# Rework of the prologue: layernorm schedule, router-logit layout in PSUM, and the split of the Winograd input transform between VectorE and GpSimd

A Trainium2 kernel in raw Bass for eight cores, reviewed for correctness before it was run.

## The reference

~~~python
import numpy as np
import jax
import jax.numpy as jnp
def _softmax(x, axis=-1):
    return jax.nn.softmax(x, axis=axis)
def _gelu(x):
    return jax.nn.gelu(x, approximate=True)
def _silu(x):
    return jax.nn.silu(x)
def _sigmoid(x):
    return jax.nn.sigmoid(x)
def _layernorm(x, axis=-1, eps=1e-5):
    m = jnp.mean(x, axis=axis, keepdims=True)
    v = jnp.var(x, axis=axis, keepdims=True)
    return (x - m) / jnp.sqrt(v + eps)
def _scatter_add(tgt, idx, src, axis=0):
    return tgt.at[idx].add(src)
def _segment_sum(src, seg, n):
    return jax.ops.segment_sum(src, seg, n)
kernel_name = 'mk_recurrent_d1_jaxref_4096_7d1c74'
def setup_inputs(seed: int = 0):
    np.random.seed(seed)
    _w = jnp.asarray
    def _L0_attn_setup():
        import jax, jax.numpy as jnp
        import numpy as np
        from jax import lax
        BLOCK_LEN = 128
        NEG_INF = -1000000000.0
        key = jax.random.key(seed)
        ks = jax.random.split(key, 8)
        N, L, Dm = (2, 8192, 4096)
        W, H, dh = (1024, 16, 64)
        s = lambda fan: 1.0 / np.sqrt(fan)
        return {'inputs': jax.random.normal(ks[0], (N, L, Dm), jnp.float32), 'conv_w': jax.random.normal(ks[1], (3, Dm, 3 * W), jnp.float32) * s(3 * Dm), 'conv_b': jnp.zeros((3 * W,), jnp.float32), 'wq': jax.random.normal(ks[2], (W, H, dh), jnp.float32) * s(W), 'bq': jnp.zeros((H, dh), jnp.float32), 'wk': jax.random.normal(ks[3], (W, H, dh), jnp.float32) * s(W), 'bk': jnp.zeros((H, dh), jnp.float32), 'wv': jax.random.normal(ks[4], (W, H, dh), jnp.float32) * s(W), 'bv': jnp.zeros((H, dh), jnp.float32), 'wo': jax.random.normal(ks[5], (H, dh, W), jnp.float32) * s(H * dh), 'bo': jnp.zeros((W,), jnp.float32), 'proj_w': jax.random.normal(ks[6], (W, Dm), jnp.float32) * s(W), 'proj_b': jnp.zeros((Dm,), jnp.float32)}
    _L0_attn_in = _L0_attn_setup()
    def _L0_ffn_setup():
        import jax, jax.numpy as jnp
        import numpy as np
        K_TOP = 8
        key = jax.random.key(seed)
        k1, k2, k3 = jax.random.split(key, 3)
        B, S, H, E = (4, 4096, 4096, 64)
        hidden_states = jax.random.normal(k1, (B, S, H), dtype=jnp.float32)
        router_weight = jax.random.normal(k2, (E, H), dtype=jnp.float32)
        router_bias = jnp.zeros((E,), dtype=jnp.float32)
        expert_bias = jax.random.normal(k3, (E, H), dtype=jnp.float32) * 0.1
        return {'hidden_states': hidden_states, 'router_weight': router_weight, 'router_bias': router_bias, 'expert_bias': expert_bias}
    _L0_ffn_in = _L0_ffn_setup()
    _d = {
        "L0_attn_inputs": _L0_attn_in["inputs"],
        "L0_attn_conv_w": _L0_attn_in["conv_w"],
        "L0_attn_conv_b": _L0_attn_in["conv_b"],
        "L0_attn_wq": _L0_attn_in["wq"],
        "L0_attn_bq": _L0_attn_in["bq"],
        "L0_attn_wk": _L0_attn_in["wk"],
        "L0_attn_bk": _L0_attn_in["bk"],
        "L0_attn_wv": _L0_attn_in["wv"],
        "L0_attn_bv": _L0_attn_in["bv"],
        "L0_attn_wo": _L0_attn_in["wo"],
        "L0_attn_bo": _L0_attn_in["bo"],
        "L0_attn_proj_w": _L0_attn_in["proj_w"],
        "L0_attn_proj_b": _L0_attn_in["proj_b"],
        "L0_ffn_router_weight": _L0_ffn_in["router_weight"],
        "L0_ffn_router_bias": _L0_ffn_in["router_bias"],
        "L0_ffn_expert_bias": _L0_ffn_in["expert_bias"],
    }
    _x0 = _d["L0_attn_inputs"]
    _d["L0_attn_inputs"] = jax.random.normal(jax.random.fold_in(jax.random.key(seed), 1), (2, 4096, 4096), dtype=_x0.dtype)
    del _x0
    return _d
def reference(L0_attn_inputs, L0_attn_conv_w, L0_attn_conv_b, L0_attn_wq, L0_attn_bq, L0_attn_wk, L0_attn_bk, L0_attn_wv, L0_attn_bv, L0_attn_wo, L0_attn_bo, L0_attn_proj_w, L0_attn_proj_b, L0_ffn_router_weight, L0_ffn_router_bias, L0_ffn_expert_bias):
    def _L0_attn_ref(inputs, conv_w, conv_b, wq, bq, wk, bk, wv, bv, wo, bo, proj_w, proj_b):
        import jax, jax.numpy as jnp
        import numpy as np
        from jax import lax
        BLOCK_LEN = 128
        NEG_INF = -1000000000.0
        N, L, Dm = inputs.shape
        x = lax.conv_general_dilated(inputs, conv_w, window_strides=(1,), padding='SAME', dimension_numbers=('NWC', 'WIO', 'NWC')) + conv_b
        q, k, v = jnp.split(x, 3, axis=-1)
        W_ = q.shape[-1]
        nb = L // BLOCK_LEN
        q = q.reshape(N * nb, BLOCK_LEN, W_)
        k = k.reshape(N * nb, BLOCK_LEN, W_)
        v = v.reshape(N * nb, BLOCK_LEN, W_)
        dh = wq.shape[-1]
        qh = jnp.einsum('btd,dhe->bthe', q, wq) + bq
        kh = jnp.einsum('btd,dhe->bthe', k, wk) + bk
        vh = jnp.einsum('btd,dhe->bthe', v, wv) + bv
        scale = 1.0 / jnp.sqrt(jnp.asarray(dh, qh.dtype))
        scores = jnp.einsum('bqhe,bkhe->bhqk', qh * scale, kh)
        causal = jnp.tril(jnp.ones((BLOCK_LEN, BLOCK_LEN), bool))
        scores = jnp.where(causal, scores, NEG_INF)
        p = jax.nn.softmax(scores, axis=-1)
        o = jnp.einsum('bhqk,bkhe->bqhe', p, vh)
        o = jnp.einsum('bqhe,hed->bqd', o, wo) + bo
        o = o.reshape(N, L, W_)
        return o @ proj_w + proj_b
    def _L0_ffn_ref(hidden_states, router_weight, router_bias, expert_bias):
        import jax, jax.numpy as jnp
        import numpy as np
        K_TOP = 8
        B, S, H = hidden_states.shape
        E = router_weight.shape[0]
        T = B * S
        flat = hidden_states.reshape(T, H)
        logits = jnp.einsum('th,eh->te', flat, router_weight) + router_bias
        scores = jax.nn.softmax(logits, axis=-1)
        topk_w, topk_idx = jax.lax.top_k(scores, K_TOP)
        w_sum = topk_w.sum(axis=-1, keepdims=True)
        w_dense = jnp.zeros((T, E), dtype=scores.dtype).at[jnp.arange(T)[:, None], topk_idx].add(topk_w)
        bias_mix = jnp.einsum('te,eh->th', w_dense, expert_bias)
        out = flat * w_sum + bias_mix
        return out.reshape(B, S, H)
    x = L0_attn_inputs
    xn = _layernorm(x, axis=-1)
    s = _L0_attn_ref(xn, L0_attn_conv_w, L0_attn_conv_b, L0_attn_wq, L0_attn_bq, L0_attn_wk, L0_attn_bk, L0_attn_wv, L0_attn_bv, L0_attn_wo, L0_attn_bo, L0_attn_proj_w, L0_attn_proj_b)
    g = _silu(_L0_ffn_ref(xn, L0_ffn_router_weight, L0_ffn_router_bias, L0_ffn_expert_bias))
    x = x + s * g
    return x
~~~

## The kernel before

This version passed the check below.

~~~python
import contextlib
import numpy as np
import concourse.bass as bass
import concourse.mybir as mybir
from concourse.bass_utils import run_bass_kernel_spmd
F32 = mybir.dt.float32
BF16 = mybir.dt.bfloat16
AF = mybir.ActivationFunctionType
ALU = mybir.AluOpType
AX = mybir.AxisListType
D = 4096
NCH = 32
EPS = 1e-5
NF = 3
NU = 3
LOOK = 2
UNITS = 8
B_V = 0
B_F = 131072
B_U = B_F + NF * 6144
B_CV = B_U + NU * 4096
CVR = 9
B_KH = B_CV + CVR * 2048
B_TA = B_KH + 16384
B_TB = B_TA + 2048
B_ST = B_TB + 2048
AL_BYTES = B_ST + 4096
class Sem:
    def __init__(self, es, nc, name):
        self.h = es.enter_context(nc.semaphore(name))
        self.n = 0
class Eng:
    def __init__(self, sem):
        self.sem = sem
        self.ops = []
        self.got = {}
    def wait(self, *toks):
        for t in toks:
            if t is None:
                continue
            s, v = t
            if self.got.get(s.h.name, 0) >= v:
                continue
            self.got[s.h.name] = v
            self.ops.append(lambda e, s=s, v=v: e.wait_ge(s.h, v))
    def do(self, f, *toks, tok=False):
        self.wait(*toks)
        if not tok:
            self.ops.append(f)
            return None
        self.sem.n += 1
        self.ops.append(lambda e: f(e).then_inc(self.sem.h, 1))
        return (self.sem, self.sem.n)
    def dma(self, sem, out, in_, *toks):
        self.wait(*toks)
        sem.n += 16
        self.ops.append(lambda e: e.dma_start(out=out, in_=in_).then_inc(sem.h, 16))
        return (sem, sem.n)
    def run(self, e):
        for f in self.ops:
            f(e)
def build_program():
    nc = bass.Bass("TRN2", target_bir_lowering=False)
    def din(name, shape):
        return nc.dram_tensor(name, shape, F32, kind="ExternalInput").ap()
    d_x = din("x", [8, 128, D])
    d_xe = din("xe", [2, D])
    d_cw = din("cw", [24, 8, 128, 1536])
    d_wq = din("wq", [8, 128, 1024])
    d_wk = din("wk", [8, 128, 1024])
    d_wv = din("wv", [1024, 1024])
    d_wo = din("wo", [1024, 1024])
    d_pw = din("pw", [1024, D])
    d_rw = din("rw", [128, 2048])
    d_eb = din("eb", [64, D])
    d_cb = din("cbT", [128, 24])
    d_bq = din("bqT", [128, 8])
    d_bk = din("bkT", [128, 8])
    d_bv = din("bvT", [128, 8])
    d_bo = din("boT", [128, 8])
    d_pb = din("pb", [32, 128])
    d_rb = din("rbT", [64, 1])
    d_i128 = din("i128", [128, 128])
    d_mask4 = din("mask4", [128, 512])
    d_ones = din("ones2", [2, 128])
    d_out = nc.dram_tensor("out", [8, 128, D], F32, kind="ExternalOutput").ap()
    d_qh = nc.dram_tensor("qhs", [128, 8192], BF16, kind="Internal").ap()
    d_pbs = nc.dram_tensor("pbs", [2, 32, 128], BF16, kind="Internal").ap()
    with contextlib.ExitStack() as es:
        def sb(name, shape, dt):
            return es.enter_context(nc.sbuf_tensor(name, shape, dt))
        t_i128 = sb("tI128", [128, 128], BF16)
        t_i128f = sb("tI128f", [128, 128], F32)
        t_mask4 = sb("tMask4", [128, 512], BF16)
        t_ones = sb("tOnes", [66, 128], BF16)
        t_pb = sb("tPb", [32, 128], F32)
        t_pbh = sb("tPbh", [32, 128], BF16)
        t_pbl = sb("tPbl", [32, 128], BF16)
        t_cbT = sb("tCbT", [128, 24], F32)
        t_bqT = sb("tBqT", [128, 8], F32)
        t_bkT = sb("tBkT", [128, 8], F32)
        t_bvT = sb("tBvT", [128, 8], F32)
        t_boT = sb("tBoT", [128, 8], F32)
        t_rbT = sb("tRbT", [64, 1], F32)
        t_mv = sb("tMv", [128, 18], F32)
        t_sd = sb("tSd", [128, 9], F32)
        t_r = sb("tR", [128, 9], F32)
        t_rh = sb("tRh", [128, 9], F32)
        t_nmh = sb("tNmh", [128, 9], F32)
        t_eps = sb("tEps", [128, 1], F32)
        t_wsum = sb("tWsum", [128, 8], F32)
        t_sc = sb("tSc", [128, 8], F32)
        t_scb = sb("tScb", [128, 8], F32)
        t_wmT = sb("tWmT", [64, 1024], BF16)
        t_edge = sb("tEdge", [128, 64], F32)
        t_nm = sb("tNm", [128, 32], F32)
        t_rs = sb("tRs", [128, 32], F32)
        t_rr = sb("tRr", [128, 32], F32)
        AL = sb("AL", [128, AL_BYTES // 2], BF16)
        PS = es.enter_context(nc.psum_tensor("PS", [128, 4096], F32))
        def bfv(off, cols, parts=128):
            return AL[0:parts, off // 2:off // 2 + cols]
        def f32v(off, cols, parts=128):
            return AL[0:parts, off // 2:off // 2 + 2 * cols].bitcast(F32)
        def bank(b, n=1):
            return PS[:, 512 * b:512 * (b + n)]
        xn = f32v(B_V, 8 * D).rearrange("p (j f) -> p j f", j=8)
        vreg = bfv(B_V, 65536).rearrange("p (j c f) -> p j c f", j=8, c=NCH)
        fsl = [f32v(B_F + 6144 * i, 1536).rearrange("p (t f) -> p t f", t=3) for i in range(NF)]
        fq = [f32v(B_F + 6144 * i, 1024) for i in range(NF)]
        usl = [bfv(B_U + 4096 * i, 2048).rearrange("p (v c f) -> p v c f", v=4, c=4) for i in range(NU)]
        uq = [bfv(B_U + 4096 * i, 1024) for i in range(NU)]
        cvr = [bfv(B_CV + 2048 * i, 1024) for i in range(CVR)]
        kh = bfv(B_KH, 8192).rearrange("p (c t) -> p c t", c=8)
        ta = f32v(B_TA, 512)
        tb = f32v(B_TB, 512)
        stm = [f32v(B_ST + 2048 * i, 512) for i in range(2)]
        xe = f32v(B_F, D, 2)
        rwT = f32v(B_CV, 2048).rearrange("p (c e) -> p c e", c=NCH)
        stats = f32v(B_CV + 8192, 9 * 48)
        esb = [f32v(B_KH + 4160 * i, 516) for i in range(2)]
        osb = [f32v(B_KH + 4160 * i + 2080, 516) for i in range(2)]
        lgT = f32v(B_KH, 1024, 64)
        lgt = f32v(B_KH + 4096, 512)
        t8a = f32v(B_KH + 6144, 64)
        nm8 = f32v(B_KH + 6400, 8)
        rs8 = f32v(B_KH + 6432, 8)
        ts8 = f32v(B_KH + 6464, 8)
        def vslice(c0, n):
            return [vreg[:, j, c0:c0 + n, :].rearrange("p c f -> p (c f)") for j in range(8)]
        wvb = vslice(0, 4)
        wob = vslice(4, 4)
        pwb = vslice(8, 16)
        vh = vslice(24, 4)
        qh = vslice(28, 4)
        oT = wvb
        ao = [bfv(B_CV + 2048 * i, 1024) for i in range(8)]
        p32 = [f32v(B_F + 4096 * i, 1024) for i in range(2)]
        pbf = [bfv(B_F + 8192 + 2048 * i, 1024) for i in range(2)]
        pts = [bfv(B_F + 12288 + 2048 * i, 1024) for i in range(2)]
        ebv = bfv(B_U, D, 64)
        pbhl = AL[64:66, B_U // 2:B_U // 2 + D]
        xg = [f32v(B_F + 4096 * i, 1024) for i in range(4)]
        gw = [f32v(B_KH + 4096 * i, 1024) for i in range(4)]
        sem = {}
        def S(name):
            if name not in sem:
                sem[name] = Sem(es, nc, name)
            return sem[name]
        PE, DV, AC, GP, SY = (Eng(S(n)) for n in ("cPE", "cDV", "cAC", "cGP", "cSY"))
        def mm(out, lhsT, rhs, start, stop, *toks, tok=False, skip=False):
            return PE.do(lambda e: e.matmul(out, lhsT, rhs, start=start, stop=stop,
                                            skip_group_check=skip), *toks, tok=tok)
        def tr(out, in_, ident, *toks, tok=False):
            return PE.do(lambda e: e.transpose(out, in_, ident), *toks, tok=tok)
        def tt(eng, out, a, b, op, *toks, tok=True):
            return eng.do(lambda e: e.tensor_tensor(out, a, b, op), *toks, tok=tok)
        def act(out, in_, func, *toks, bias=0.0, scale=1.0, accum=None, tok=True):
            if accum is None:
                return AC.do(lambda e: e.activation(out, in_, func, bias=bias, scale=scale),
                             *toks, tok=tok)
            return AC.do(lambda e: e.activation(out, in_, func, bias=bias, scale=scale,
                                                accum_out=accum), *toks, tok=tok)
        k_xe = SY.dma(S("sXE"), xe, d_xe)
        k_x = [[SY.dma(S(f"sX{j}{h}"), xn[:, j, 2048 * h:2048 * h + 2048],
                       d_x[j][:, 2048 * h:2048 * h + 2048]) for h in range(2)] for j in range(8)]
        for t, d in ((t_i128f, d_i128), (t_cbT, d_cb), (t_bqT, d_bq), (t_bkT, d_bk),
                     (t_bvT, d_bv), (t_boT, d_bo), (t_rbT, d_rb), (t_pb, d_pb)):
            k_c1 = AC.dma(S("sC1"), t[:], d)
        k_c1 = AC.dma(S("sC1"), rwT.rearrange("p c e -> p (c e)"), d_rw)
        k_c1 = (S("sC1"), S("sC1").n)
        for t, d in ((t_i128[:], d_i128), (t_mask4[:], d_mask4), (t_ones[64:66, :], d_ones)):
            GP.dma(S("sC2"), t, d)
        k_c2 = (S("sC2"), S("sC2").n)
        k_eps = DV.do(lambda e: e.memset(t_eps[:], EPS), tok=True)
        def ln_stats(j, src, rows, loads):
            s0 = 48 * j
            k = None
            for c in range(8):
                k = DV.do(lambda e, c=c: e.bn_stats(stats[rows, s0 + 6 * c:s0 + 6 * c + 6],
                                                    src[rows, 512 * c:512 * c + 512]),
                          loads[c * len(loads) // 8], tok=(c == 7))
            k = DV.do(lambda e: e.bn_aggr(t_mv[rows, 2 * j:2 * j + 2], stats[rows, s0:s0 + 48]),
                      k, tok=True)
            k = act(t_sd[rows, j:j + 1], t_mv[rows, 2 * j + 1:2 * j + 2], AF.Sqrt, k, k_eps,
                    bias=t_eps[rows, :])
            k = DV.do(lambda e: e.reciprocal(t_r[rows, j:j + 1], t_sd[rows, j:j + 1]), k, tok=True)
            k = DV.do(lambda e: e.tensor_scalar(t_rh[rows, j:j + 1], t_r[rows, j:j + 1], 0.5, None,
                                                ALU.mult), k, tok=True)
            return DV.do(lambda e: e.tensor_scalar(t_nmh[rows, j:j + 1], t_mv[rows, 2 * j:2 * j + 1],
                                                   t_rh[rows, j:j + 1], -1.0, ALU.mult, ALU.mult),
                         k, tok=True)
        def ln_apply(j, src, rows, k, n):
            w = D // n
            out = []
            for q in range(n):
                sl = src[rows, w * q:w * q + w]
                out.append(act(sl, sl, AF.Identity, k, bias=t_nmh[rows, j:j + 1],
                               scale=t_rh[rows, j:j + 1]))
            return out
        r2 = slice(0, 2)
        k = ln_stats(8, xe, r2, [k_xe])
        k_xen = ln_apply(8, xe, r2, k, 1)[0]
        ed = PS[:, 0:64].rearrange("p (c s) -> p c s", c=NCH)
        for c in range(NCH):
            k_ed = tr(ed[:, c, :], xe[0:2, 128 * c:128 * c + 128], t_i128f[0:2, 0:2],
                      k_xen, k_c1, tok=(c == NCH - 1))
        k = act(t_pbh[:], t_pb[:], AF.Copy, k_c1)
        k = tt(DV, t_pbl[:], t_pb[:], t_pbh[:], ALU.subtract, k)
        SY.dma(S("sPB"), d_pbs[0], t_pbh[:], k)
        k_pbs = SY.dma(S("sPB"), d_pbs[1], t_pbl[:])
        k_edge = act(t_edge[:], PS[:, 0:64], AF.Identity, k_ed)
        all_r = slice(0, 128)
        k_xn = []
        for j in range(8):
            k = ln_stats(j, xn[:, j, :], all_r, k_x[j])
            k_xn.append(ln_apply(j, xn[:, j, :], all_r, k, 4))
        passes = [("conv", p) for p in range(9)] + [("q", 0)] + \
                 [("conv", p) for p in range(9, 17)] + [("k", 0)] + \
                 [("conv", p) for p in range(17, 24)]
        stream = [(kind, p, g) for kind, p in passes for g in range(UNITS)]
        f_free = [[k_ed] for _ in range(NF)]
        u_free = [None] * NU
        s_free = [None, None]
        u_ready = [None] * len(stream)
        def prep(n):
            if n >= len(stream):
                return
            kind, p, g = stream[n]
            f, u = n % NF, n % NU
            if kind == "conv":
                k = SY.dma(S(f"sF{f}"), fsl[f].rearrange("p t f -> p (t f)"), d_cw[p, g], *f_free[f])
                us = usl[u].rearrange("p v c f -> p v (c f)")
                k1 = act(us[:, 0::3, :], fsl[f][:, 0::2, :], AF.Copy, k, u_free[u], scale=2.0)
                st = stm[n % 2]
                k2 = tt(DV, st, fsl[f][:, 0, :], fsl[f][:, 2, :], ALU.add, k)
                tt(DV, us[:, 1, :], st, fsl[f][:, 1, :], ALU.add, k2, u_free[u], tok=False)
                k3 = tt(DV, us[:, 2, :], st, fsl[f][:, 1, :], ALU.subtract)
                f_free[f] = [k1, k3]
                u_ready[n] = [k1, k3]
            else:
                src = d_wq if kind == "q" else d_wk
                k = SY.dma(S(f"sF{f}"), fq[f], src[g], *f_free[f])
                k1 = DV.do(lambda e: e.tensor_copy(uq[u], fq[f]), k, u_free[u], tok=True)
                f_free[f] = [k1]
                u_ready[n] = [k1]
        drip = []
        def dripped(n):
            for _ in range(n):
                if drip:
                    drip.pop(0)()
        p_lg = PS[0:64, 2048:3072]
        bE, bO = bank(6), bank(7)
        k_ecopy = k_ocopy = None
        k_v = [None] * NCH
        k_rt = [None] * NCH
        k_eo = [None] * NCH
        k_pool = [None] * NCH
        eo_free = [[None], [None]]
        k_pass = {}
        rd = {}
        u_next = 0
        def h2(a):
            return a.rearrange("p (h f) -> p h f", h=2)
        def conv_unit(n, setb, v_toks):
            kind, p, g = stream[n]
            u = n % NU
            PE.wait(*u_ready[n])
            k = None
            for cc in range(4):
                c = 4 * g + cc
                PE.wait(v_toks[c])
                for v in (1, 2, 3, 0):
                    k = mm(h2(bank(setb + v)), usl[u][:, v, cc, :],
                           vreg[:, 2 * v:2 * v + 2, c, :],
                           c == 0, c == NCH - 1, tok=(cc == 3 and v == 0))
            u_free[u] = k
            return k
        PE.wait(k_edge)
        for n in range(LOOK):
            prep(n)
        for st_ in range(NCH + 3):
            c = st_
            if c < NCH:
                i = c % 2
                for j in range(4):
                    k = tr(bE[:, 128 * j:128 * j + 128], xn[:, j, 128 * c:128 * c + 128],
                           t_i128f[:], k_xn[j][c // 8], k_ecopy, tok=(j == 3))
                k_te = k
                for j in range(4):
                    k = tr(bO[:, 128 * j:128 * j + 128], xn[:, 4 + j, 128 * c:128 * c + 128],
                           t_i128f[:], k_xn[4 + j][c // 8], k_ocopy, tok=(j == 3))
                k_to = k
                k_ecopy = act(esb[i][:, 0:512], bE, AF.Copy, k_te, *eo_free[i])
                k_ocopy = act(osb[i][:, 1:513], bO, AF.Copy, k_to)
                GP.do(lambda e, i=i, c=c: e.tensor_copy(esb[i][:, 512:513], t_edge[:, 2 * c + 1:2 * c + 2]),
                      k_edge, *eo_free[i])
                k_p = GP.do(lambda e, i=i, c=c: e.tensor_copy(osb[i][:, 0:1], t_edge[:, 2 * c:2 * c + 1]),
                            tok=True)
                E0, E1 = esb[i][:, 0:512], esb[i][:, 1:513]
                O0, O1 = osb[i][:, 0:512], osb[i][:, 1:513]
                def vout(v):
                    return vreg[:, 2 * v:2 * v + 2, c, :]
                tt(DV, vout(1), h2(E0), h2(O1), ALU.add, k_ecopy, k_ocopy, tok=False)
                tt(DV, vout(2), h2(O1), h2(E0), ALU.subtract, tok=False)
                tt(DV, vout(3), h2(E0), h2(E1), ALU.subtract, k_p, tok=False)
                k_v[c] = tt(DV, vout(0), h2(O0), h2(O1), ALU.subtract)
                k_eo[c] = (k_ecopy, k_ocopy)
            c = st_ - 1
            if 0 <= c < NCH:
                i = c % 2
                mm(p_lg[:, 0:512], rwT[:, c, :], esb[i][:, 0:512], c == 0, c == NCH - 1,
                   k_eo[c][0], k_c1)
                k_rt[c] = mm(p_lg[:, 512:1024], rwT[:, c, :], osb[i][:, 1:513], c == 0, c == NCH - 1,
                             k_eo[c][1], tok=True)
                eo_free[i] = [k_v[c], k_rt[c]]
            c = st_ - 2
            if c >= 0 and c % 4 == 3:
                g = c // 4
                prep(g + LOOK)
                k_pass[0] = conv_unit(g, 0, k_v)
        n_done = UNITS
        k_lg = []
        for h in range(2):
            k_lg.append(DV.do(lambda e, h=h: e.tensor_scalar(
                lgT[:, 512 * h:512 * h + 512], p_lg[:, 512 * h:512 * h + 512], 2.0, t_rbT[:],
                ALU.mult, ALU.add), k_rt[NCH - 1], k_v[NCH - 1], tok=True))
        k_lgfree = k_lg[1]
        lgt3 = lgt.rearrange("p (j f) -> p j f", j=8)
        t8a3 = t8a.rearrange("p (j k) -> p j k", j=8)
        def each(f, n, *toks):
            k = None
            for j in range(n):
                k = DV.do(lambda e, j=j: f(e, j), *toks, tok=(j == n - 1))
            return k
        def router_pe1(pb_):
            k = None
            for j in range(8):
                k = tr(pb_[:, 64 * j:64 * j + 64], lgT[:, 128 * j:128 * j + 128],
                       t_i128f[0:64, 0:64], *k_lg, tok=(j == 7))
            rd["k"] = DV.do(lambda e: e.tensor_copy(lgt, pb_), k, tok=True)
            return rd["k"]
        def r_max():
            rd["k"] = DV.do(lambda e: e.reduce_max(nm8, lgt3, axis=AX.X, negate=True), rd["k"], tok=True)
        def r_sub():
            rd["k"] = each(lambda e, j: e.tensor_scalar(lgt3[:, j, :], lgt3[:, j, :],
                                                        nm8[:, j:j + 1], None, ALU.add), 8, rd["k"])
        def r_exp():
            rd["k"] = act(lgt, lgt, AF.Exp, rd["k"])
        def r_top():
            rd["k"] = each(lambda e, j: e.max(t8a3[:, j, :], lgt3[:, j, :]), 8, rd["k"])
        def r_sum():
            DV.do(lambda e: e.reduce_sum(ts8, t8a3, axis=AX.X), rd["k"])
            k = DV.do(lambda e: e.reduce_sum(rs8, lgt3, axis=AX.X), tok=True)
            rd["k"] = DV.do(lambda e: e.reciprocal(rs8, rs8), k, tok=True)
        def r_keep():
            k = tt(DV, t_wsum[:], ts8, rs8, ALU.mult, rd["k"])
            k = tt(DV, t_sc[:], t_wsum[:], t_r[:, 0:8], ALU.mult, k)
            k = tt(DV, t_scb[:], t_sc[:], t_mv[:, 0:16:2], ALU.mult, k)
            rd["sc"] = DV.do(lambda e: e.tensor_scalar(t_scb[:], t_scb[:], -1.0, None, ALU.mult),
                             k, tok=True)
            rd["k"] = each(lambda e, j: e.scalar_tensor_tensor(
                lgt3[:, j, :], lgt3[:, j, :], t8a[:, 8 * j + 7:8 * j + 8], lgt3[:, j, :],
                ALU.is_ge, ALU.mult), 8)
        def r_norm():
            rd["k"] = each(lambda e, j: e.tensor_scalar(lgt3[:, j, :], lgt3[:, j, :],
                                                        rs8[:, j:j + 1], None, ALU.mult), 8, rd["k"])
        def router_pe2(pa, pb_):
            k = None
            for j in range(8):
                dst = (pa, pb_)[j // 4][0:64, 128 * (j % 4):128 * (j % 4) + 128]
                k = tr(dst, lgt3[:, j, :], t_i128f[:], rd["k"], tok=(j % 4 == 3))
                if j % 4 == 3:
                    h = j // 4
                    rd["wm"] = DV.do(lambda e, h=h, b_=(pa, pb_)[h]: e.tensor_copy(
                        t_wmT[:, 512 * h:512 * h + 512], b_[0:64, :]), k, tok=True)
            return rd["wm"]
        cv_tok = {}
        cv_free = [k_rt[NCH - 1]] * CVR
        set_free = [None, None]
        def b8(z):
            return z.rearrange("p (b t) -> p b t", b=8)
        def eo(z, e):
            return z.rearrange("p (b e t) -> p b e t", b=8, e=2)[:, :, e, :]
        def evac_parts(p, setb, si, kp):
            i = p % CVR
            st = {}
            def e0():
                st["a"] = act(ta, bank(setb + 1), AF.Identity, kp, st_prev.get("d"),
                              bias=t_cbT[:, p:p + 1])
            def e1():
                st["b"] = tt(DV, tb, bank(setb + 2), ta, ALU.add, st["a"])
            def e2():
                st["y0"] = tt(DV, eo(cvr[i], 0), b8(bank(setb)), b8(tb), ALU.add, st["b"], cv_free[i])
            def e3():
                st["d1"] = tt(DV, ta, ta, bank(setb + 2), ALU.subtract)
            def e4():
                st["d"] = tt(DV, eo(cvr[i], 1), b8(ta), b8(bank(setb + 3)), ALU.subtract, st["d1"])
                st_prev["d"] = st["d"]
                cv_tok[p] = st["d"]
                set_free[si] = st["d"]
            return [e0, e1, e2, e3, e4]
        st_prev = {}
        def proj_unit(n, setb, si, kind, g, cv0):
            u = n % NU
            pr = setb + 2 * (g % 2)
            PE.wait(*u_ready[n])
            PE.wait(pj_free[g % 2])
            k = None
            for kc in range(8):
                for h in range(2):
                    k = mm(bank(pr + h), uq[u][:, 128 * kc:128 * kc + 128],
                           cvr[(cv0 + kc) % CVR][:, 512 * h:512 * h + 512],
                           kc == 0, kc == 7, cv_tok[cv0 + kc], tok=(kc == 7 and h == 1))
            u_free[u] = k
            bias, sc = (t_bqT, 0.125) if kind == "q" else (t_bkT, 1.0)
            for h in range(2):
                ke = act(kh[:, g, 512 * h:512 * h + 512], bank(pr + h), AF.Identity, k, kh_free[0],
                         k_bq, bias=bias[:, g:g + 1], scale=sc)
            pj_free[g % 2] = ke
            set_free[si] = ke
            for kc in range(8):
                cv_free[(cv0 + kc) % CVR] = k
            return ke
        k_bq = DV.do(lambda e: e.tensor_scalar(t_bqT[:], t_bqT[:], 0.125, None, ALU.mult),
                     k_c1, tok=True)
        kh_free = [None]
        pj_free = [None, None]
        drip.extend(evac_parts(0, 0, 0, k_pass[0]))
        si = 1
        set_free[1] = k_lgfree
        set_free[0] = None
        k_unit23 = []
        for pi, (kind, p) in enumerate(passes[1:], 1):
            setb = 4 * si
            if kind == "conv":
                while drip and set_free[si] is None:
                    drip.pop(0)()
                PE.wait(set_free[si])
                if p == 1:
                    PE.wait(k_ecopy, k_ocopy)
                if p == 2:
                    PE.wait(router_pe1(bank(setb)))
                    drip.extend([r_max, r_sub, r_exp, r_top, r_sum, r_keep, r_norm])
                if p == 5:
                    while drip:
                        drip.pop(0)()
                    PE.wait(router_pe2(bank(setb), bank(setb + 3)))
                for g in range(UNITS):
                    prep(n_done + LOOK)
                    dripped(1)
                    k_pass[p] = conv_unit(n_done, setb, k_v)
                    if p == 23:
                        k_unit23.append(k_pass[p])
                    n_done += 1
                set_free[si] = None
                drip.extend(evac_parts(p, setb, si, k_pass[p]))
            else:
                while drip:
                    drip.pop(0)()
                PE.wait(set_free[si])
                if kind == "q":
                    kh_free[0] = rd["wm"]
                else:
                    kh_free[0] = k_qsp
                pj_free[0] = pj_free[1] = None
                for g in range(UNITS):
                    prep(n_done + LOOK)
                    ke = proj_unit(n_done, setb, si, kind, g, 0 if kind == "q" else 8)
                    n_done += 1
                if kind == "q":
                    k_qsp = SY.dma(S("sQS"), d_qh, kh.rearrange("p c t -> p (c t)"), ke)
                k_kh = ke
            si ^= 1
        while drip:
            drip.pop(0)()
        for kc in range(8):
            k_wv = GP.dma(S("sWV"), wvb[kc], d_wv[128 * kc:128 * kc + 128, :], k_unit23[0])
        for kc in range(8):
            k_wo = GP.dma(S("sWO"), wob[kc], d_wo[128 * kc:128 * kc + 128, :], k_unit23[1])
        for kc in range(8):
            k_pw = GP.dma(S("sPW"), pwb[kc], d_pw[128 * kc:128 * kc + 128, :], k_unit23[5])
        for c in range(8):
            k_qh = SY.dma(S("sQL"), qh[c], d_qh[:, 1024 * c:1024 * c + 1024], k_unit23[7], k_qsp)
        def blk2(a, b):
            return a[:, 128 * b:128 * b + 128]
        setb = 4 * si
        PE.wait(set_free[si], k_wv)
        vfree = [(), ()]
        k_vh = []
        for b in range(8):
            pr = setb + 2 * (b % 2)
            PE.wait(*vfree[b % 2])
            for h in range(2):
                for kc in range(8):
                    k = mm(bank(pr + h), blk2(cvr[(16 + kc) % CVR], b),
                           wvb[kc][:, 512 * h:512 * h + 512], kc == 0, kc == 7,
                           cv_tok[16 + kc], tok=(kc == 7))
                if h == 0:
                    ke0 = act(vh[b][:, 0:512], bank(pr), AF.Copy, k)
                else:
                    ke1 = DV.do(lambda e, b=b, pr=pr: e.tensor_copy(vh[b][:, 512:1024], bank(pr + 1)),
                                k, tok=True)
            vfree[b % 2] = (ke0, ke1)
            k_vh.append((ke0, ke1))
        k_vpe = k
        bS = [[bank(0), bank(1)], [bank(2), bank(3)]]
        bT = bank(4).bitcast(BF16)
        bA = bank(6)
        bW = [bank(5), bank(7)]
        NHB = 16
        a = [dict() for _ in range(NHB)]
        def at_s(n):
            b, h = divmod(n, 2)
            i = n % 2
            if n == 0:
                PE.wait(k_kh, k_qh, k_c2, cv_tok[23], *k_vh[6], *k_vh[7])
            if n >= 2:
                PE.wait(a[n - 2]["exp"])
            for par in range(2):
                mm(bS[i][par], t_i128[:], t_mask4[:], True, False)
            for q in range(4):
                for par in range(2):
                    rows = slice(64 * par, 64 * par + 64)
                    a[n]["s"] = mm(bS[i][par][:, 128 * q:128 * q + 128],
                                   blk2(qh[4 * h + q], b)[rows], blk2(kh[:, 4 * h + q, :], b)[rows],
                                   False, q == 3, tok=(q == 3 and par == 1))
        def at_max(n):
            i = n % 2
            for par in range(2):
                o = 16 * i + 4 * par
                a[n]["max"] = DV.do(lambda e, par=par, o=o: e.reduce_max(
                    t_nm[:, o:o + 4], bS[i][par].rearrange("p (q t) -> p q t", q=4),
                    axis=AX.X, negate=True), a[n]["s"], tok=True)
        def at_exp(n):
            i = n % 2
            if n >= 2:
                AC.wait(a[n - 2]["nrm"])
            for par in range(2):
                for q in range(4):
                    o = 16 * i + 4 * par + q
                    z = 512 * par + 128 * q
                    a[n]["exp"] = act(p32[i][:, z:z + 128], bS[i][par][:, 128 * q:128 * q + 128], AF.Exp,
                                      a[n]["max"], bias=t_nm[:, o:o + 1], accum=t_rs[:, o:o + 1],
                                      tok=(par == 1 and q == 3))
        def at_nrm(n):
            i = n % 2
            o = 16 * i
            k = DV.do(lambda e: e.reciprocal(t_rr[:, o:o + 8], t_rs[:, o:o + 8]), a[n]["exp"], tok=True)
            if n >= 2:
                DV.wait(a[n - 2]["t"])
            a[n]["nrm"] = tt(DV, pbf[i].rearrange("p (q t) -> p q t", q=8),
                             p32[i].rearrange("p (q t) -> p q t", q=8),
                             t_rr[:, o:o + 8].unsqueeze(2).to_broadcast([128, 8, 128]), ALU.mult, k)
        def at_t(n):
            i = n % 2
            PE.wait(a[n]["nrm"])
            if n >= 1:
                PE.wait(a[n - 1]["pts"])
            for z in range(8):
                a[n]["t"] = tr(bT[:, 128 * z:128 * z + 128], pbf[i][:, 128 * z:128 * z + 128],
                               t_i128[:], tok=(z == 7))
        def at_pts(n):
            i = n % 2
            if n >= 2:
                AC.wait(a[n - 2]["pv"])
            a[n]["pts"] = act(pts[i], bT, AF.Copy, a[n]["t"])
        def at_pv(n):
            b, h = divmod(n, 2)
            i = n % 2
            PE.wait(a[n]["pts"])
            if n >= 1:
                PE.wait(a[n - 1]["o"])
            for q in range(4):
                for par in range(2):
                    hd = 2 * (4 * h + q) + par
                    z = 512 * par + 128 * q
                    a[n]["pv"] = mm(bA[64 * par:64 * par + 64, 128 * q:128 * q + 128],
                                    vh[b][:, 64 * hd:64 * hd + 64], pts[i][:, z:z + 128],
                                    True, True, tok=(q == 3 and par == 1), skip=True)
        def at_o(n):
            b, h = divmod(n, 2)
            dst = vreg[:, 4 * h:4 * h + 4, 0:4, :].rearrange("p j c f -> p j (c f)")
            dst = dst[:, :, 128 * b:128 * b + 128]
            bias = t_bvT[:, 4 * h:4 * h + 4].unsqueeze(2).to_broadcast([128, 4, 128])
            a[n]["o"] = tt(DV, dst, bA.rearrange("p (j t) -> p j t", j=4), bias, ALU.add,
                           a[n]["pv"], k_vpe)
        k_ao = {}
        w_free = [None, None]
        def wo_group(j):
            PE.wait(a[4 * j + 3]["o"], k_wo)
            for c in range(8):
                dst = bW[c % 2][:, 0:256]
                PE.wait(w_free[c % 2])
                for kc in range(8):
                    k = mm(dst, wob[kc][:, 128 * c:128 * c + 128],
                           oT[kc][:, 256 * j:256 * j + 256], kc == 0, kc == 7,
                           tok=(kc == 7), skip=True)
                out = ao[c].rearrange("p (e j b t) -> p j b e t", e=2, j=4, b=2)[:, j]
                dst = dst.rearrange("p (b e t) -> p b e t", b=2, e=2)
                if c % 2 == 0:
                    w_free[0] = act(out, dst, AF.Identity, k, k_vpe, bias=t_boT[:, c:c + 1])
                else:
                    w_free[1] = DV.do(lambda e, out=out, dst=dst, c=c: e.tensor_scalar(
                        out, dst, t_boT[:, c:c + 1], None, ALU.add), k, k_vpe, tok=True)
            k_ao[j] = (w_free[0], w_free[1])
        for n in range(NHB + 2):
            if n < NHB:
                at_s(n)
                at_max(n)
                at_exp(n)
            if 0 <= n - 1 < NHB:
                at_nrm(n - 1)
                at_t(n - 1)
                at_pts(n - 1)
            if 0 <= n - 2 < NHB:
                at_pv(n - 2)
                at_o(n - 2)
                if (n - 2) % 4 == 3:
                    wo_group((n - 2) // 4)
        last = a[NHB - 1]
        k_eb = GP.dma(S("sEB"), ebv, d_eb, k_unit23[7])
        for i in range(2):
            k_pb = SY.dma(S("sPB2"), pbhl[i:i + 1, :],
                          d_pbs[i].rearrange("(o a) b -> o (a b)", o=1), k_pbs, k_unit23[7])
        NM = 32
        NX = 4
        def piece(m):
            q, s4 = divmod(m, 4)
            return q // 2 + 4 * (q % 2), 1024 * s4
        x_tok = [None] * NM
        z_tok = [None] * NM
        g_tok = [None] * NM
        s_tok = [None] * NM
        m_tok = [None] * NM
        o_tok = [None] * NM
        w_tok = [None] * NM
        def load(m):
            if m < NM:
                t, s0 = piece(m)
                w = o_tok[m - NX] if m >= NX else last["pv"]
                x_tok[m] = SY.dma(S(f"sXG{m % NX}"), xg[m % NX], d_x[t][:, s0:s0 + 1024], w)
        def finish(m):
            t, s0 = piece(m)
            i = m % 4
            m_tok[m] = tt(DV, gw[i], bank(4 * (m % 2), 2), gw[i], ALU.mult, g_tok[m], s_tok[m])
            o_tok[m] = tt(GP, gw[i], gw[i], xg[i], ALU.add, m_tok[m], x_tok[m])
            load(m + NX)
            w_tok[m] = SY.dma(S(f"sOUT{i}"), d_out[t][:, s0:s0 + 1024], gw[i], o_tok[m])
        for m in range(NX):
            load(m)
        PE.wait(last["exp"], a[NHB - 2]["exp"], last["pts"], last["o"], *k_ao[3], k_eb, k_pb)
        DV.wait(last["s"], rd["sc"])
        for m in range(NM):
            t, s0 = piece(m)
            i = m % 4
            sb0 = 4 * (m % 2)
            if m >= 2:
                PE.wait(z_tok[m - 2], m_tok[m - 2])
            PE.wait(*k_ao[t % 4])
            for h in range(2):
                c0 = s0 + 512 * h
                kg = mm(bank(sb0 + 2 + h), t_wmT[:, 128 * t:128 * t + 128], ebv[:, c0:c0 + 512],
                        True, True, tok=(h == 1))
            for h in range(2):
                c0 = s0 + 512 * h
                for kc in range(8):
                    mm(bank(sb0 + h), ao[kc][:, 128 * t:128 * t + 128], pwb[kc][:, c0:c0 + 512],
                       kc == 0, False, k_pw)
                s_tok[m] = mm(bank(sb0 + h), t_ones[64:66, :], pbhl[:, c0:c0 + 512], False, True,
                              tok=(h == 1))
            z_tok[m] = DV.do(lambda e, i=i, t=t, sb0=sb0: e.scalar_tensor_tensor(
                gw[i], xg[i], t_sc[:, t:t + 1], bank(sb0 + 2, 2), ALU.mult, ALU.add),
                x_tok[m], kg, w_tok[m - 4] if m >= 4 else None, tok=True)
            g_tok[m] = act(gw[i], gw[i], AF.Silu, z_tok[m], bias=t_scb[:, t:t + 1])
            if m >= 1:
                finish(m - 1)
        finish(NM - 1)
        SY.wait(*w_tok[NM - 4:])
        with nc.Block() as blk:
            blk.sync(SY.run)
            blk.gpsimd(GP.run)
            blk.tensor(PE.run)
            blk.vector(DV.run)
            blk.scalar(AC.run)
    return nc
def _prep(inputs):
    f32 = np.float32
    def arr(name):
        return np.asarray(inputs[name], f32)
    def cont(z):
        return np.ascontiguousarray(z)
    x = arr("L0_attn_inputs").reshape(8192, D)
    cw = cont(arr("L0_attn_conv_w").reshape(3, 8, 4, 128, 24, 128).transpose(4, 1, 3, 0, 2, 5)
              .reshape(24, 8, 128, 1536))
    def heads(name):
        return cont(arr(name).reshape(8, 128, 8, 128).transpose(2, 1, 0, 3).reshape(8, 128, 1024))
    pos = np.concatenate([2 * np.arange(64), 2 * np.arange(64) + 1])
    m1 = np.where(pos[None, :] <= pos[:, None], f32(0.0), f32(-1e9)).astype(f32)
    common = dict(
        cw=cw, wq=heads("L0_attn_wq"), wk=heads("L0_attn_wk"),
        wv=cont(arr("L0_attn_wv").reshape(1024, 1024)),
        wo=cont(arr("L0_attn_wo").reshape(1024, 1024)),
        pw=cont(arr("L0_attn_proj_w")),
        rw=cont(arr("L0_ffn_router_weight").reshape(64, 32, 128).transpose(2, 1, 0).reshape(128, 2048)),
        eb=cont(arr("L0_ffn_expert_bias")),
        cbT=cont(arr("L0_attn_conv_b").reshape(24, 128).T),
        bqT=cont(arr("L0_attn_bq").reshape(8, 128).T),
        bkT=cont(arr("L0_attn_bk").reshape(8, 128).T),
        bvT=cont(arr("L0_attn_bv").reshape(8, 128).T),
        boT=cont(arr("L0_attn_bo").reshape(8, 128).T),
        pb=cont(arr("L0_attn_proj_b").reshape(32, 128)),
        rbT=cont(arr("L0_ffn_router_bias").reshape(64, 1)),
        i128=np.eye(128, dtype=f32),
        mask4=cont(np.concatenate([m1] * 4, axis=1)),
        ones2=np.ones((2, 128), f32),
    )
    zrow = np.zeros((1, D), f32)
    maps = []
    for c in range(8):
        lo = c * 1024
        xs = x[lo:lo + 1024]
        left = zrow if lo % 4096 == 0 else x[lo - 1:lo]
        right = zrow if (lo + 1024) % 4096 == 0 else x[lo + 1024:lo + 1025]
        m = dict(common)
        m["x"] = cont(np.concatenate([xs[0::2], xs[1::2]], 0).reshape(8, 128, D))
        m["xe"] = cont(np.concatenate([left, right], 0))
        maps.append(m)
    return maps
def kernel(**inputs):
    maps = _prep(inputs)
    nc = build_program()
    res = run_bass_kernel_spmd(nc, maps, core_ids=list(range(8)))
    out = np.empty((8, 1024, D), np.float32)
    for c, r in enumerate(res.results):
        y = np.asarray(r["out"]).reshape(1024, D)
        out[c, 0::2] = y[:512]
        out[c, 1::2] = y[512:]
    return out.reshape(2, 4096, D)
~~~

## The change

The change shortens the start of the kernel. It loads even and odd row blocks alternately, overlaps one block's variance and square root with the next block's statistics, and obtains the halved reciprocal deviation directly as 1/sqrt(4·var + 4·eps). Router logits for even and odd tokens go to the two partition halves of one PSUM bank, so one evacuation and four full 128×128 transposes replace two evacuations and eight half-height transposes. One of the four transform outputs moves to GpSimd, and first-pass convolution matmuls are issued chunk by chunk instead of in groups of four.

~~~diff
--- before.py
+++ after.py
@@ -78,9 +78,9 @@
     d_bk = din("bkT", [128, 8])
     d_bv = din("bvT", [128, 8])
     d_bo = din("boT", [128, 8])
     d_pb = din("pb", [32, 128])
-    d_rb = din("rbT", [64, 1])
+    d_rb = din("rbT", [128, 1])
     d_i128 = din("i128", [128, 128])
     d_mask4 = din("mask4", [128, 512])
     d_ones = din("ones2", [2, 128])
     d_out = nc.dram_tensor("out", [8, 128, D], F32, kind="ExternalOutput").ap()
@@ -100,12 +100,11 @@
         t_bqT = sb("tBqT", [128, 8], F32)
         t_bkT = sb("tBkT", [128, 8], F32)
         t_bvT = sb("tBvT", [128, 8], F32)
         t_boT = sb("tBoT", [128, 8], F32)
-        t_rbT = sb("tRbT", [64, 1], F32)
+        t_rbT = sb("tRbT", [128, 1], F32)
         t_mv = sb("tMv", [128, 18], F32)
         t_sd = sb("tSd", [128, 9], F32)
-        t_r = sb("tR", [128, 9], F32)
         t_rh = sb("tRh", [128, 9], F32)
         t_nmh = sb("tNmh", [128, 9], F32)
         t_eps = sb("tEps", [128, 1], F32)
         t_wsum = sb("tWsum", [128, 8], F32)
@@ -139,9 +138,9 @@
         rwT = f32v(B_CV, 2048).rearrange("p (c e) -> p c e", c=NCH)
         stats = f32v(B_CV + 8192, 9 * 48)
         esb = [f32v(B_KH + 4160 * i, 516) for i in range(2)]
         osb = [f32v(B_KH + 4160 * i + 2080, 516) for i in range(2)]
-        lgT = f32v(B_KH, 1024, 64)
+        lgT = f32v(B_KH, 512)
         lgt = f32v(B_KH + 4096, 512)
         t8a = f32v(B_KH + 6144, 64)
         nm8 = f32v(B_KH + 6400, 8)
         rs8 = f32v(B_KH + 6432, 8)
@@ -182,32 +181,37 @@
             return AC.do(lambda e: e.activation(out, in_, func, bias=bias, scale=scale,
                                                 accum_out=accum), *toks, tok=tok)
         k_xe = SY.dma(S("sXE"), xe, d_xe)
         k_x = [[SY.dma(S(f"sX{j}{h}"), xn[:, j, 2048 * h:2048 * h + 2048],
-                       d_x[j][:, 2048 * h:2048 * h + 2048]) for h in range(2)] for j in range(8)]
-        for t, d in ((t_i128f, d_i128), (t_cbT, d_cb), (t_bqT, d_bq), (t_bkT, d_bk),
+                       d_x[j][:, 2048 * h:2048 * h + 2048]) for h in range(2)]
+               for j in (0, 4, 1, 5, 2, 6, 3, 7)]
+        k_x = [k_x[i] for i in (0, 2, 4, 6, 1, 3, 5, 7)]
+        k_i128f = AC.dma(S("sC0"), t_i128f[:], d_i128)
+        for t, d in ((t_cbT, d_cb), (t_bqT, d_bq), (t_bkT, d_bk),
                      (t_bvT, d_bv), (t_boT, d_bo), (t_rbT, d_rb), (t_pb, d_pb)):
-            k_c1 = AC.dma(S("sC1"), t[:], d)
-        k_c1 = AC.dma(S("sC1"), rwT.rearrange("p c e -> p (c e)"), d_rw)
+            AC.dma(S("sC1"), t[:], d)
+        AC.dma(S("sC1"), rwT.rearrange("p c e -> p (c e)"), d_rw)
         k_c1 = (S("sC1"), S("sC1").n)
         for t, d in ((t_i128[:], d_i128), (t_mask4[:], d_mask4), (t_ones[64:66, :], d_ones)):
             GP.dma(S("sC2"), t, d)
         k_c2 = (S("sC2"), S("sC2").n)
-        k_eps = DV.do(lambda e: e.memset(t_eps[:], EPS), tok=True)
-        def ln_stats(j, src, rows, loads):
+        k_eps = DV.do(lambda e: e.memset(t_eps[:], 4.0 * EPS), tok=True)
+        def ln_stats(j, src, rows, loads, c0, c1):
             s0 = 48 * j
             k = None
-            for c in range(8):
+            for c in range(c0, c1):
                 k = DV.do(lambda e, c=c: e.bn_stats(stats[rows, s0 + 6 * c:s0 + 6 * c + 6],
                                                     src[rows, 512 * c:512 * c + 512]),
                           loads[c * len(loads) // 8], tok=(c == 7))
+            return k
+        def ln_var(j, rows, k):
+            s0 = 48 * j
             k = DV.do(lambda e: e.bn_aggr(t_mv[rows, 2 * j:2 * j + 2], stats[rows, s0:s0 + 48]),
                       k, tok=True)
-            k = act(t_sd[rows, j:j + 1], t_mv[rows, 2 * j + 1:2 * j + 2], AF.Sqrt, k, k_eps,
-                    bias=t_eps[rows, :])
-            k = DV.do(lambda e: e.reciprocal(t_r[rows, j:j + 1], t_sd[rows, j:j + 1]), k, tok=True)
-            k = DV.do(lambda e: e.tensor_scalar(t_rh[rows, j:j + 1], t_r[rows, j:j + 1], 0.5, None,
-                                                ALU.mult), k, tok=True)
+            return act(t_sd[rows, j:j + 1], t_mv[rows, 2 * j + 1:2 * j + 2], AF.Sqrt, k, k_eps,
+                       bias=t_eps[rows, :], scale=4.0)
+        def ln_coef(j, rows, k):
+            k = DV.do(lambda e: e.reciprocal(t_rh[rows, j:j + 1], t_sd[rows, j:j + 1]), k, tok=True)
             return DV.do(lambda e: e.tensor_scalar(t_nmh[rows, j:j + 1], t_mv[rows, 2 * j:2 * j + 1],
                                                    t_rh[rows, j:j + 1], -1.0, ALU.mult, ALU.mult),
                          k, tok=True)
         def ln_apply(j, src, rows, k, n):
@@ -218,24 +222,27 @@
                 out.append(act(sl, sl, AF.Identity, k, bias=t_nmh[rows, j:j + 1],
                                scale=t_rh[rows, j:j + 1]))
             return out
         r2 = slice(0, 2)
-        k = ln_stats(8, xe, r2, [k_xe])
-        k_xen = ln_apply(8, xe, r2, k, 1)[0]
+        k = ln_var(8, r2, ln_stats(8, xe, r2, [k_xe], 0, 8))
+        k_xen = ln_apply(8, xe, r2, ln_coef(8, r2, k), 1)[0]
         ed = PS[:, 0:64].rearrange("p (c s) -> p c s", c=NCH)
         for c in range(NCH):
             k_ed = tr(ed[:, c, :], xe[0:2, 128 * c:128 * c + 128], t_i128f[0:2, 0:2],
-                      k_xen, k_c1, tok=(c == NCH - 1))
-        k = act(t_pbh[:], t_pb[:], AF.Copy, k_c1)
-        k = tt(DV, t_pbl[:], t_pb[:], t_pbh[:], ALU.subtract, k)
-        SY.dma(S("sPB"), d_pbs[0], t_pbh[:], k)
-        k_pbs = SY.dma(S("sPB"), d_pbs[1], t_pbl[:])
-        k_edge = act(t_edge[:], PS[:, 0:64], AF.Identity, k_ed)
+                      k_xen, k_i128f, tok=(c == NCH - 1))
         all_r = slice(0, 128)
-        k_xn = []
-        for j in range(8):
-            k = ln_stats(j, xn[:, j, :], all_r, k_x[j])
-            k_xn.append(ln_apply(j, xn[:, j, :], all_r, k, 4))
+        k_xn = [None] * 8
+        k_sd = None
+        for i in range(8):
+            j = (i % 2) * 4 + i // 2
+            ln_stats(j, xn[:, j, :], all_r, k_x[j], 0, 2)
+            if i:
+                jp = ((i - 1) % 2) * 4 + (i - 1) // 2
+                k_xn[jp] = ln_apply(jp, xn[:, jp, :], all_r, ln_coef(jp, all_r, k_sd), 4)
+            k_sd = ln_var(j, all_r, ln_stats(j, xn[:, j, :], all_r, k_x[j], 2, 8))
+            if i == 1:
+                k_edge = act(t_edge[:], PS[:, 0:64], AF.Identity, k_ed)
+        k_xn[7] = ln_apply(7, xn[:, 7, :], all_r, ln_coef(7, all_r, k_sd), 4)
         passes = [("conv", p) for p in range(9)] + [("q", 0)] + \
                  [("conv", p) for p in range(9, 17)] + [("k", 0)] + \
                  [("conv", p) for p in range(17, 24)]
         stream = [(kind, p, g) for kind, p in passes for g in range(UNITS)]
@@ -268,9 +275,9 @@
         def dripped(n):
             for _ in range(n):
                 if drip:
                     drip.pop(0)()
-        p_lg = PS[0:64, 2048:3072]
+        p_lg = bank(4)
         bE, bO = bank(6), bank(7)
         k_ecopy = k_ocopy = None
         k_v = [None] * NCH
         k_rt = [None] * NCH
@@ -281,21 +288,22 @@
         rd = {}
         u_next = 0
         def h2(a):
             return a.rearrange("p (h f) -> p h f", h=2)
-        def conv_unit(n, setb, v_toks):
+        def conv_unit(n, setb, v_toks, ccs=range(4)):
             kind, p, g = stream[n]
             u = n % NU
             PE.wait(*u_ready[n])
             k = None
-            for cc in range(4):
+            for cc in ccs:
                 c = 4 * g + cc
-                PE.wait(v_toks[c])
+                PE.wait(*v_toks[c])
                 for v in (1, 2, 3, 0):
                     k = mm(h2(bank(setb + v)), usl[u][:, v, cc, :],
                            vreg[:, 2 * v:2 * v + 2, c, :],
                            c == 0, c == NCH - 1, tok=(cc == 3 and v == 0))
-            u_free[u] = k
+            if 3 in ccs:
+                u_free[u] = k
             return k
         PE.wait(k_edge)
         for n in range(LOOK):
             prep(n)
@@ -322,31 +330,31 @@
                 def vout(v):
                     return vreg[:, 2 * v:2 * v + 2, c, :]
                 tt(DV, vout(1), h2(E0), h2(O1), ALU.add, k_ecopy, k_ocopy, tok=False)
                 tt(DV, vout(2), h2(O1), h2(E0), ALU.subtract, tok=False)
-                tt(DV, vout(3), h2(E0), h2(E1), ALU.subtract, k_p, tok=False)
-                k_v[c] = tt(DV, vout(0), h2(O0), h2(O1), ALU.subtract)
+                k_v0 = tt(GP, vout(0), h2(O0), h2(O1), ALU.subtract, k_ecopy, k_ocopy, k_p)
+                k_v[c] = (tt(DV, vout(3), h2(E0), h2(E1), ALU.subtract, k_p), k_v0)
                 k_eo[c] = (k_ecopy, k_ocopy)
             c = st_ - 1
             if 0 <= c < NCH:
                 i = c % 2
-                mm(p_lg[:, 0:512], rwT[:, c, :], esb[i][:, 0:512], c == 0, c == NCH - 1,
-                   k_eo[c][0], k_c1)
-                k_rt[c] = mm(p_lg[:, 512:1024], rwT[:, c, :], osb[i][:, 1:513], c == 0, c == NCH - 1,
-                             k_eo[c][1], tok=True)
-                eo_free[i] = [k_v[c], k_rt[c]]
-            c = st_ - 2
-            if c >= 0 and c % 4 == 3:
-                g = c // 4
-                prep(g + LOOK)
-                k_pass[0] = conv_unit(g, 0, k_v)
+                mm(p_lg[0:64, :], rwT[:, c, :], esb[i][:, 0:512], c == 0, c == NCH - 1,
+                   k_eo[c][0], k_c1, skip=True)
+                k_rt[c] = mm(p_lg[64:128, :], rwT[:, c, :], osb[i][:, 1:513], c == 0, c == NCH - 1,
+                             k_eo[c][1], tok=True, skip=True)
+                eo_free[i] = [*k_v[c], k_rt[c]]
+            c = st_ - 3
+            if c >= 0:
+                if c % 4 == 0:
+                    prep(c // 4 + LOOK)
+                k_pass[0] = conv_unit(c // 4, 0, k_v, [c % 4])
         n_done = UNITS
-        k_lg = []
-        for h in range(2):
-            k_lg.append(DV.do(lambda e, h=h: e.tensor_scalar(
-                lgT[:, 512 * h:512 * h + 512], p_lg[:, 512 * h:512 * h + 512], 2.0, t_rbT[:],
-                ALU.mult, ALU.add), k_rt[NCH - 1], k_v[NCH - 1], tok=True))
-        k_lgfree = k_lg[1]
+        k = act(t_pbh[:], t_pb[:], AF.Copy, k_c1)
+        k = tt(DV, t_pbl[:], t_pb[:], t_pbh[:], ALU.subtract, k)
+        SY.dma(S("sPB"), d_pbs[0], t_pbh[:], k)
+        k_pbs = SY.dma(S("sPB"), d_pbs[1], t_pbl[:])
+        k_lgfree = DV.do(lambda e: e.tensor_scalar(lgT, p_lg, 2.0, t_rbT[:], ALU.mult, ALU.add),
+                         k_rt[NCH - 1], *k_v[NCH - 1], tok=True)
         lgt3 = lgt.rearrange("p (j f) -> p j f", j=8)
         t8a3 = t8a.rearrange("p (j k) -> p j k", j=8)
         def each(f, n, *toks):
             k = None
@@ -354,12 +362,14 @@
                 k = DV.do(lambda e, j=j: f(e, j), *toks, tok=(j == n - 1))
             return k
         def router_pe1(pb_):
             k = None
-            for j in range(8):
-                k = tr(pb_[:, 64 * j:64 * j + 64], lgT[:, 128 * j:128 * j + 128],
-                       t_i128f[0:64, 0:64], *k_lg, tok=(j == 7))
-            rd["k"] = DV.do(lambda e: e.tensor_copy(lgt, pb_), k, tok=True)
+            for j in range(4):
+                k = tr(pb_[:, 128 * j:128 * j + 128], lgT[:, 128 * j:128 * j + 128],
+                       t_i128f[:], k_lgfree, tok=(j == 3))
+            rd["k"] = DV.do(lambda e: e.tensor_copy(
+                lgt.rearrange("p (e j f) -> p j e f", e=2, j=4),
+                pb_.rearrange("p (j e f) -> p j e f", e=2, j=4)), k, tok=True)
             return rd["k"]
         def r_max():
             rd["k"] = DV.do(lambda e: e.reduce_max(nm8, lgt3, axis=AX.X, negate=True), rd["k"], tok=True)
         def r_sub():
@@ -374,9 +384,10 @@
             k = DV.do(lambda e: e.reduce_sum(rs8, lgt3, axis=AX.X), tok=True)
             rd["k"] = DV.do(lambda e: e.reciprocal(rs8, rs8), k, tok=True)
         def r_keep():
             k = tt(DV, t_wsum[:], ts8, rs8, ALU.mult, rd["k"])
-            k = tt(DV, t_sc[:], t_wsum[:], t_r[:, 0:8], ALU.mult, k)
+            k = DV.do(lambda e: e.scalar_tensor_tensor(t_sc[:], t_wsum[:], 2.0, t_rh[:, 0:8],
+                                                       ALU.mult, ALU.mult), k, tok=True)
             k = tt(DV, t_scb[:], t_sc[:], t_mv[:, 0:16:2], ALU.mult, k)
             rd["sc"] = DV.do(lambda e: e.tensor_scalar(t_scb[:], t_scb[:], -1.0, None, ALU.mult),
                              k, tok=True)
             rd["k"] = each(lambda e, j: e.scalar_tensor_tensor(
@@ -729,9 +740,9 @@
         bkT=cont(arr("L0_attn_bk").reshape(8, 128).T),
         bvT=cont(arr("L0_attn_bv").reshape(8, 128).T),
         boT=cont(arr("L0_attn_bo").reshape(8, 128).T),
         pb=cont(arr("L0_attn_proj_b").reshape(32, 128)),
-        rbT=cont(arr("L0_ffn_router_bias").reshape(64, 1)),
+        rbT=cont(np.tile(arr("L0_ffn_router_bias").reshape(64, 1), (2, 1))),
         i128=np.eye(128, dtype=f32),
         mask4=cont(np.concatenate([m1] * 4, axis=1)),
         ones2=np.ones((2, 128), f32),
     )
~~~

## The check

The check is the build for the chip, then a run in the instruction-level simulator with its race detector on. The run must end, and the outputs must be finite and agree with the reference within bounds. The ways it can end:

A. it passes
B. a data race: two accesses to the same memory (SBUF, PSUM or DRAM) that nothing orders, a PSUM bank conflict among them
C. a semaphore race: a wait that different increments can meet, or an increment or clear that is not ordered with a wait and can change what the wait sees
D. deadlock or hang: instructions wait on each other for ever, whether the build finds the cycle, the simulator stops, or the run times out
E. NaN or inf turns up in an output or on the way
F. wrong values: finite, but they differ from the reference by more than the check allows
G. a read of memory that was never written or still holds another tile's data, or an access out of bounds
H. the build refuses the kernel: no space, an operand or instruction that the hardware rules do not allow, or a check of the builder such as low-precision accumulation
I. the chip stops the program with an error

## The review, before the run

**Router bank (least trusted).** `p_lg = bank(4)` now holds two accumulation groups that stay open together over 32 chunks: `p_lg[0:64, :]` and `p_lg[64:128, :]`, each with `start` at `c == 0`.
- The Trainium skill's PSUM page says a first matmul clears written-bits over its bank only in the 32-partition quadrants it writes. Quadrants 0–1 and 2–3 are disjoint, so the odd group's start leaves the even group's bits set. A whole-bank clear would lose chunk 0 of the even tokens.
- `skip=True` lifts the group check. M=64 output at partition 64 has a precedent in `at_pv`, though in bf16 and without accumulation.
- The only reader is `k_lgfree`, after `k_rt[NCH - 1]`. Pass 1 reuses banks 4–7 only after `set_free[1] = k_lgfree` plus `k_ecopy, k_ocopy`.

**Logit layout.** Transposing block j puts tokens on partitions and columns at 128j+64e+f. The copy writes 256e+64j+f = 64(4e+j)+f, which is the old block order t=4e+j. `t_rbT` is tiled to 128 rows on host and device.

**GpSimd transform.** `vout(0)` overwrites `xn` blocks 0 and 1 of chunk c.
- It waits for `k_ecopy, k_ocopy, k_p`. The first two follow all eight transposes of the chunk; `k_p` covers GpSimd's own write of `osb[i][:, 0:1]`.
- `k_v[c]` is now a pair. Every consumer unpacks it: `PE.wait(*v_toks[c])`, `eo_free[i] = [*k_v[c], k_rt[c]]` and `*k_v[NCH - 1]`.
- ACT therefore cannot refill `osb` while GpSimd reads it.
- VectorE no longer reads `O0`. Its `E1` read still waits for `k_p`.

**Aliases in `B_KH`.** `lgT` covers bytes 0–2047, over `esb[0]`. `lgt` and `t8a` overlie `osb[0]`, `esb[1]` and `osb[1]`. All are written by VectorE after it has waited for PE, VectorE and GpSimd at chunk 31. In-order completion covers chunk 30.

**Layernorm order.**
- Loads run 0,4,1,5,2,6,3,7, and the index list (0,2,4,6,1,3,5,7) restores `k_x` by block.
- For i=1..7 `jp` is 0,4,1,5,2,6,3; block 7 follows the loop, so all eight `k_xn` entries are set.
- `ln_coef` uses the previous `k_sd` before it is reassigned. The split statistics still raise their token at c=7, before `bn_aggr`.
- In-place apply waits for coefficients computed after all statistics reads.
- PE skips waits on lower ACT counts only after a higher count was reached, which is sound for an in-order engine.
- ACT and VectorE alternate without a cycle: Sqrt(0), coef(0), apply(0), Sqrt(4).

**Numerics.** sqrt(4v+4e) is 2·sqrt(v+e), so `t_rh` is 0.5·r. `r_keep` restores 2·wsum·rh = wsum·r. No use of `t_r` remains.

**Unit pipeline.**
- `prep(c // 4 + LOOK)` runs at c%4==0. For unit g+2 it takes the slot of unit g−1, whose `u_free` was set at the preceding stage.
- The loop prepares units 2..9; the next call outside is `prep(10)`.
- c reaches 31 at `st_`=34, the last trip. Only cc==3, v==0 carries a token, so `k_pass[0]` ends as a real token.

**Constants and semaphores.**
- `t_i128f` has its own `sC0`, waited for before the first PE transpose.
- `sC1` counts eight DMAs, 128, and `k_c1` is that full value.
- ACT waits for `k_c1` at the moved `t_pbh` copy, before any evacuation reads `t_cbT`. VectorE inherits it through the `t_pbl` subtract before reading `t_rbT`.
- The moved `sPB` stores sit in SY's queue behind preps 0..9, so nothing in the loop waits behind them.

**Edge columns.** `k_edge` is emitted at i==1. PE still waits for it before writing bank 0 again, and GpSimd waits for it before copying.

**Build.** The new operand shapes are ordinary: a three-free-dim copy from PSUM, an immediate scalar in `scalar_tensor_tensor`, and fp32 inputs with bf16 output on GpSimd. fp32 matmul at column position 64 is the one unproven form.

Chances: A 0.87, B 0.03, C 0.01, D 0.02, E 0.01, F 0.03, G 0.01, H 0.02, I 0.00.

Forecast: A

## The result

The version passed the check. It also gave the right result on a Trainium2 chip.

## An earlier try

An earlier version of this change failed with a data race:

~~~text
RaceCondition: Single-core race (core 0)
READ(AL) without proper synchronization with prior op WRITE(AL) which is Pool instruction #9, but this READ is only synchronized with Pool instructions through #4.
Prior Instruction I-787 :  PL TensorCopy out=[dt.float32@AL_set+45576:[[51200, 128], [1, 1]]] in=[dt.float32@tEdge_set:[[64, 128], [1, 1]]]  update:S[cGP]++1
Current Instruction I-790 :  PL TensorTensor out=[dt.bfloat16@AL_set:[[102400, 128], [8192, 2], [1, 256]]] in=[dt.float32@AL_set+45576:[[51200, 128], [1, 512]], dt.float32@AL_set+45577:[[51200, 128], [1, 512]]] op=AluOpType.subtract  update:S[cGP]++1
~~~

From that version to this one:

~~~diff
--- before.py
+++ after.py
@@ -331,7 +331,7 @@
                     return vreg[:, 2 * v:2 * v + 2, c, :]
                 tt(DV, vout(1), h2(E0), h2(O1), ALU.add, k_ecopy, k_ocopy, tok=False)
                 tt(DV, vout(2), h2(O1), h2(E0), ALU.subtract, tok=False)
-                k_v0 = tt(GP, vout(0), h2(O0), h2(O1), ALU.subtract, k_ecopy, k_ocopy)
+                k_v0 = tt(GP, vout(0), h2(O0), h2(O1), ALU.subtract, k_ecopy, k_ocopy, k_p)
                 k_v[c] = (tt(DV, vout(3), h2(E0), h2(E1), ALU.subtract, k_p), k_v0)
                 k_eo[c] = (k_ecopy, k_ocopy)
             c = st_ - 1
~~~

## Which parts matter

Each of these was run through the same check:

- the change without its part at lines 82 to 107 (from `d_rb = din("rbT", [64, 1])`) of the kernel before: was refused by the build ("AssertionError: tensor_scalar scalar2 partition size mismatch: AP[0] has 64 partitions, AP[1] has 128 partitions /   line 716, in build_program: blk.vector(DV.run) /   line 61, in run: f(e)")

## Why

**GpSimd transform: the earlier try decides this place.** `vout(0)` moved from VectorE to GpSimd. It reads `O0 = osb[i][:, 0:512]`. Columns 1..511 of that come from ACT (`k_ocopy`). Column 0 comes from a GpSimd `tensor_copy` of `t_edge`, issued just before.

The earlier try waited only for `k_ecopy, k_ocopy`. The tool named the unordered pair: a Pool TensorCopy from `tEdge` writing `AL_set+45576`, then a Pool TensorTensor reading from that same address. `B_KH` is byte 180224, so `osb[0]` starts at byte 182304, which is float32 index 45576. That is column 0 of `osb[0]`.

Two instructions in program order on one engine were not accepted as ordered. The next version differs only by `k_p` in the wait list, and it passed.

While VectorE computed this output, the `k_p` wait on the instruction before it covered the same read. Moving the instruction left that wait behind.

**The transform's other edges, by code reading.**
- The output overwrites chunk c of `xn` blocks 0 and 1. `k_ecopy` and `k_ocopy` wait for `k_te` and `k_to`, which follow the transposes that read this chunk.
- `k_v[c]` is now a pair of tokens. `PE.wait(*v_toks[c])` makes the matmuls wait for both engines, and `eo_free[i] = [*k_v[c], k_rt[c]]` holds back the refill of `esb` and `osb`. Keeping only the VectorE token would have left PE's read of `vout(0)` and the refill unordered with GpSimd (not run).

**Router bank.** Two accumulation groups stay open in `bank(4)` over 32 chunks, in `p_lg[0:64, :]` and `p_lg[64:128, :]`. The Trainium skill's PSUM page states that a starting matmul clears written-bits only in the 32-partition quadrants it writes, so the odd group's start does not touch the even group. The same two groups on one set of partitions and the same columns would have lost the even group's first chunk to the odd start and run together into one sum after it (not run).

The single evacuation needs a 128-row bias. The run without the part at lines 82 to 107 was refused: `tensor_scalar scalar2 partition size mismatch: AP[0] has 64 partitions, AP[1] has 128 partitions`. Widening `t_rbT` is therefore required; `d_rb` is widened with it so that one load fills all 128 rows.

The copy after the transposes sends column 128j+64e+f to 256e+64j+f, which restores block order t = 4e+j. Omitting that permutation would have mixed tokens and given wrong values (not run).

**Layernorm.** `scale=4.0` with bias `4.0 * EPS` gives 2·sqrt(v+eps), so the reciprocal is half of 1/sqrt(v+eps). `r_keep` restores the factor with the immediate 2.0.

Loads are issued in the order 0,4,1,5,2,6,3,7, each on its own `sX{j}{h}` semaphore, and the list (0,2,4,6,1,3,5,7) puts tokens back by block. Without it, `ln_stats(1, …)` would wait on block 4's semaphores (not run).

**First-pass units.** With c = `st_` − 3, unit g issues one chunk per stage. In `conv_unit`, `u_free` is set only when `3 in ccs`, and for g ≥ 1 `prep(c // 4 + LOOK)` at c%4==0 reuses the slot that unit g−1 released one stage earlier.

**Not settled.** Only one part was left out on its own. The layernorm schedule, the load order and the chunkwise units are supported by the pass as a whole and by reading. Nothing shown measures speed.

## On a chip

A simulator pass leaves open whether silicon keeps written-bits apart for two fp32 groups on different quadrants of one bank. The quadrant rule cited above supports that, and the reported chip run gave the right result. Nothing shown says whether the GpSimd subtract saves time; by the skill's SBUF page its reads contend with VectorE instructions that have two SBUF inputs, as the neighbouring transforms do.

## The review in hindsight

The forecast was right. The deciding step was the line "`k_p` covers GpSimd's own write of `osb[i][:, 0:1]`". It treats a same-engine write and read as an edge that needs a token, and the earlier try failed on exactly that edge.

The router bank was ranked as least trusted and was closed by quadrant: 0–1 against 2–3. The pass and the chip result agree with that. "`t_rbT` is tiled to 128 rows on host and device" names, in its device side, the part whose absence the build refused, though the review did not say that a 64-row scalar would be rejected.

The aliases, the semaphore counts and the `prep` slot arithmetic were worked with numbers and hold against the code. No real flaw shows.

## What to carry to other kernels

When an instruction moves to another engine, list every operand's last writer again, including writers on the new engine itself. A wait that protected it may have belonged to a neighbour on the old queue, and the race detector did not accept program order on GpSimd in its place. When an output grows from 64 to 128 partitions, check that each per-partition scalar operand grows with it. Before two accumulation groups are left open in one PSUM bank on trn2, check which 32-partition quadrants each output writes, since a starting matmul clears the written-bits over the whole bank in those quadrants.
